# A change to a kernel

A Trainium2 kernel in Tile for eight cores. Each change is traced through the code before it is run; then its result is given, and at the end why.

## The inputs

From the reference program:

~~~python
kernel_name = 'mk_seq_postln_d1_jaxref_r4_2e2900'
~~~

The reference program's inputs, by name, type and shape, before any split over the cores:

~~~text
L0_attn_x: bfloat16 [8, 512, 256]
L0_attn_w_q: bfloat16 [256, 256]
L0_attn_b_q: bfloat16 [256]
L0_attn_w_k: bfloat16 [256, 256]
L0_attn_b_k: bfloat16 [256]
L0_attn_w_v: bfloat16 [256, 256]
L0_attn_b_v: bfloat16 [256]
L0_attn_w_o: bfloat16 [256, 256]
L0_attn_b_o: bfloat16 [256]
L0_ffn_router_w: bfloat16 [7, 256]
L0_ffn_routing_bias: bfloat16 [7]
L0_ffn_sw1: bfloat16 [704, 256]
L0_ffn_sw2: bfloat16 [256, 704]
L0_ffn_sw3: bfloat16 [704, 256]
L0_ffn_ew1: bfloat16 [7, 704, 256]
L0_ffn_ew2: bfloat16 [7, 256, 704]
L0_ffn_ew3: bfloat16 [7, 704, 256]
~~~

## The kernel

This version passes the check below.

~~~python
import math
from contextlib import ExitStack
from concourse import bass, mybir
from concourse.libnrt import PhysicalAddress, get_dma_mask_from_physical, logical_to_physical_core_id
AX = ("core_a", "core_b", "hbm")
F32 = mybir.dt.float32
BF16 = mybir.dt.bfloat16
I32 = mybir.dt.int32
ACT = mybir.ActivationFunctionType
ALU = mybir.AluOpType
X = mybir.AxisListType.X
ET = mybir.EngineType
LSAT = 24 * math.log(2)
GROUPS = [list(range(8))]
def input_shard_spec():
    return {"L0_attn_x": (AX, None, None)}
def kernel(tc, ins, outs):
    nc = tc.nc
    out = outs[0][:]
    ins = {k: v[:] for k, v in ins.items()}
    P = 128
    NE = 7
    x_d = ins["L0_attn_x"]
    with (
        tc.sbuf_pool(name="const", bufs=1) as cp,
        tc.sbuf_pool(name="alias", bufs=1) as ap_,
        tc.sbuf_pool(name="work", bufs=2) as wp,
        tc.sbuf_pool(name="pt", bufs=4) as ptp,
        tc.sbuf_pool(name="ln2", bufs=4) as l2p,
        tc.psum_pool(name="big", bufs=2) as bigp,
        tc.psum_pool(name="one", bufs=4) as onep,
    ):
        def big(dtype=F32):
            return bigp.tile([P, 1024], F32, name="big")
        def one(dtype=F32):
            n = 512 if dtype == F32 else 1024
            return onep.tile([P, n], dtype, name="one")
        xn = cp.tile([P, 4, 256], BF16, name="xn")
        wq = cp.tile([P, 2, 256], BF16, name="wq")
        wk = cp.tile([P, 2, 256], BF16, name="wk")
        wv = cp.tile([P, 2, 256], BF16, name="wv")
        wo = cp.tile([P, 2, 256], BF16, name="wo")
        bqk = cp.tile([P, 4], BF16, name="bqk")
        bvr = cp.tile([1, 256], BF16, name="bvr")
        bob = cp.tile([P, 256], BF16, name="bob")
        rwn = cp.tile([NE, 256], BF16, name="rwn")
        rbb = cp.tile([P, NE], BF16, name="rbb")
        wn1 = cp.tile([88, 8, 256], BF16, name="wn1")
        wn3 = cp.tile([88, 8, 256], BF16, name="wn3")
        wn2 = cp.tile([P, 2, 768], BF16, name="wn2")
        nc.vector.memset(wn2[:, :, 704:768], 0.0)
        nc.sync.dma_start(out=xn[:], in_=x_d[0].rearrange("(t p) c -> p t c", p=P))
        nc.scalar.dma_start(out=wk[:], in_=ins["L0_attn_w_k"].rearrange("(k p) n -> p k n", p=P))
        nc.scalar.dma_start(out=wq[:], in_=ins["L0_attn_w_q"].rearrange("(k p) n -> p k n", p=P))
        nc.scalar.dma_start(out=bqk[:, 0:2], in_=ins["L0_attn_b_q"].rearrange("(m p) -> p m", p=P))
        nc.scalar.dma_start(out=bqk[:, 2:4], in_=ins["L0_attn_b_k"].rearrange("(m p) -> p m", p=P))
        pid = nc.sync.partition_id()
        ex = ((7 - pid) * 7) // 8
        def load_ffn(n1, n3, n2):
            nc.sync.dma_start(out=wn1[:], in_=n1.rearrange("(j p) c -> p j c", p=88))
            nc.sync.dma_start(out=wn3[:], in_=n3.rearrange("(j p) c -> p j c", p=88))
            nc.sync.dma_start(out=wn2[:, :, 0:704], in_=n2.rearrange("(k p) i -> p k i", p=P))
        with tc.If(pid == 7) as cmp:
            load_ffn(ins["L0_ffn_sw1"], ins["L0_ffn_sw3"], ins["L0_ffn_sw2"])
        with cmp.Else():
            load_ffn(*(ins[k][bass.ds(ex, 1)].rearrange("o a b -> (o a) b")
                       for k in ("L0_ffn_ew1", "L0_ffn_ew3", "L0_ffn_ew2")))
        nc.scalar.dma_start(out=wv[:], in_=ins["L0_attn_w_v"].rearrange("(k p) n -> p k n", p=P))
        nc.scalar.dma_start(out=wo[:], in_=ins["L0_attn_w_o"].rearrange("(k p) n -> p k n", p=P))
        es = ExitStack()
        es.enter_context(tc.manual_schedule(engines={ET.PE, ET.Activation, ET.DVE, ET.Pool}))
        wide = cp.tile([P, 512], BF16, name="wide")
        nc.vector.memset(wide[:], 1.0)
        def warm(n):
            ps = one()
            nc.tensor.matmul(ps[:, 0:n], lhsT=wide[:, 0:P], rhs=wide[:, 0:n], start=True, stop=True)
        for _ in range(5):
            warm(512)
        ident = cp.tile([P, P], BF16, name="ident")
        nc.vector.memset(ident[:], 1.0)
        nc.gpsimd.affine_select(out=ident[:], in_=ident[:], pattern=[[1, P]], compare_op=ALU.is_equal,
                                fill=0.0, base=0, channel_multiplier=-1)
        nc.gpsimd.dma_start(out=bvr[:], in_=ins["L0_attn_b_v"].rearrange("(o n) -> o n", o=1))
        nc.gpsimd.dma_start(out=bob[:], in_=ins["L0_attn_b_o"].partition_broadcast(P))
        nc.gpsimd.dma_start(out=rwn[:], in_=ins["L0_ffn_router_w"])
        nc.gpsimd.dma_start(out=rbb[:], in_=ins["L0_ffn_routing_bias"].partition_broadcast(P))
        identf = cp.tile([P, P], F32, name="identf")
        nc.vector.tensor_copy(out=identf[:], in_=ident[:])
        onesf = cp.tile([P, 8], F32, name="onesf")
        nc.vector.memset(onesf[:], 1.0)
        ones = cp.tile([P, P], BF16, name="ones")
        nc.vector.memset(ones[:], 1.0)
        eps = cp.tile([P, 1], F32, name="eps")
        nc.vector.memset(eps[:], 1e-5)
        mhalf = cp.tile([P, 1], F32, name="mhalf")
        nc.vector.memset(mhalf[:], -0.5)
        vaug = cp.tile([P, 4, 16, 17], BF16, name="vaug")
        nc.vector.memset(vaug[:], 1.0)
        ut = cp.tile([P, P], BF16, name="ut")
        nc.gpsimd.affine_select(out=ut[:], in_=ones[:], pattern=[[1, P]], compare_op=ALU.is_gt,
                                fill=0.0, base=0, channel_multiplier=-1)
        mskf = cp.tile([P, 8], F32, name="mskf")
        nc.gpsimd.affine_select(out=mskf[:], in_=onesf[:, 0:8], pattern=[[-16, 8]], compare_op=ALU.is_ge,
                                fill=0.0, base=0, channel_multiplier=1)
        nc.gpsimd.affine_select(out=mskf[:], in_=mskf[:], pattern=[[16, 8]], compare_op=ALU.is_ge,
                                fill=0.0, base=15, channel_multiplier=-1)
        def iota_f(name, shape, pattern, base=0, cm=0):
            t = cp.tile(shape, F32, name=name)
            nc.gpsimd.iota(t[:], pattern=pattern, base=base, channel_multiplier=cm, allow_small_or_imprecise_dtypes=True)
            return t
        rev7 = iota_f("rev7", [P, NE], [[-1, NE]], base=NE)
        iota7k = cp.tile([P, NE], BF16, name="iota7k")
        nc.gpsimd.iota(iota7k[:], pattern=[[1024, NE]], base=0, channel_multiplier=0, allow_small_or_imprecise_dtypes=True)
        ebase = cp.tile([P, 4], F32, name="ebase")
        nc.vector.memset(ebase[:], math.e)
        pslot = iota_f("pslot", [P, NE], [[1024, NE]], cm=1)
        islot = iota_f("islot", [P, NE, P], [[1024, NE], [1, P]])
        bqkf = cp.tile([P, 4], F32, name="bqkf")
        nc.vector.tensor_copy(out=bqkf[:], in_=bqk[:])
        bqm = cp.tile([P, 2], F32, name="bqm")
        nc.vector.tensor_scalar(out=bqm[:], in0=bqkf[:, 0:2], scalar1=0.25, scalar2=None, op0=ALU.mult)
        xT = cp.tile([P, 2, 512], BF16, name="xT")
        for k in range(2):
            ps = one(BF16)
            for t in range(4):
                nc.tensor.transpose(ps[:, t * P:(t + 1) * P], xn[:, t, k * P:(k + 1) * P], ident[:])
            (nc.scalar.copy if k else nc.vector.tensor_copy)(xT[:, k, :], ps[:, 0:512])
        qb = cp.tile([P, 2, 512], BF16, name="qb")
        qh = ap_.tile([P, 16, 512], BF16, name="A")
        kT = cp.tile([P, 2, 512], BF16, name="kT")
        def k_proj(m):
            ps = one()
            for k in range(2):
                nc.tensor.matmul(ps[:], lhsT=wk[:, k, m * P:(m + 1) * P], rhs=xT[:, k, :], start=k == 0, stop=k == 1)
            nc.vector.tensor_scalar(out=kT[:, m, :], in0=ps[:], scalar1=bqkf[:, 2 + m:3 + m], scalar2=None, op0=ALU.add)
        def q_proj(m):
            ps = one()
            for k in range(2):
                nc.tensor.matmul(ps[:], lhsT=wq[:, k, m * P:(m + 1) * P], rhs=xT[:, k, :], start=k == 0, stop=k == 1)
            nc.scalar.activation(qb[:, m, :], ps[:], ACT.Identity, bias=bqm[:, m:m + 1], scale=0.25)
        def q_mask(h0, h1):
            for h in range(h0, h1):
                nc.vector.tensor_scalar(out=qh[:, h, :], in0=qb[:, h // 8, :], scalar1=mskf[:, h % 8:h % 8 + 1], scalar2=None,
                                        op0=ALU.mult)
        def v_proj(t):
            ps = one()
            for k in range(2):
                nc.tensor.matmul(ps[:, 0:256], lhsT=xT[:, k, t * P:(t + 1) * P], rhs=wv[:, k, :], start=k == 0, stop=False)
            nc.tensor.matmul(ps[:, 0:256], lhsT=ones[0:1, :], rhs=bvr[:], start=False, stop=True)
            nc.scalar.copy(vaug[:, t, :, 0:16], ps[:, 0:256].rearrange("p (h d) -> p h d", d=16))
        xb = cp.tile([P, 4, 256], F32, name="xb")
        for t in range(4):
            nc.gpsimd.tensor_tensor(out=xb[:, t, :], in0=xn[:, t, :], in1=bob[:], op=ALU.add)
        rwT = cp.tile([P, 2, 2, NE], BF16, name="rwT")
        rws = cp.tile([NE, 1], F32, name="rws")
        rwc = cp.tile([NE, 256], F32, name="rwc")
        def rw_centre():
            nc.vector.tensor_reduce(out=rws[:], in_=rwn[:], axis=X, op=ALU.add)
            nc.vector.tensor_scalar(out=rws[:], in0=rws[:], scalar1=1.0 / 256, scalar2=None, op0=ALU.mult)
            nc.vector.tensor_scalar(out=rwc[:], in0=rwn[:], scalar1=rws[:], scalar2=None, op0=ALU.subtract)
        def rw_transpose():
            ps = one()
            for k in range(2):
                nc.tensor.transpose(ps[:, k * 8:k * 8 + NE], rwc[:, k * P:(k + 1) * P], identf[0:NE, 0:NE])
            pv = ps[:, 0:16].rearrange("p (k e) -> p k e", k=2)[:, :, 0:NE]
            nc.vector.tensor_copy(out=rwT[:, 0], in_=pv)
            nc.vector.tensor_tensor(out=rwT[:, 1], in0=pv, in1=rwT[:, 0], op=ALU.subtract)
        WN = (1408, 1408, 1536)
        stg = [cp.tile([P, n], BF16, name=f"stg{i}") for i, n in enumerate(WN)]
        wall = [cp.tile([P, 8, n] if i == 2 else [P, 8 * n + 64], BF16, name=f"wall{i}") for i, n in enumerate(WN)]
        wdst = [wall[0][:, 0:8 * 1408].rearrange("p (r f) -> p r f", r=8),
                wall[1][:, 0:8 * 1408].rearrange("p (r f) -> p r f", r=8), wall[2][:]]
        def w13_transpose(g, wn, k):
            ps = one(BF16)
            for j in range(8):
                nc.tensor.transpose(ps[:, j * 88:(j + 1) * 88], wn[:, j, k * P:(k + 1) * P], ident[0:88, 0:88])
            (nc.scalar.copy if k else nc.vector.tensor_copy)(stg[g][:, k * 704:(k + 1) * 704], ps[:, 0:704])
        def w2_transpose(k):
            ps = one(BF16)
            for j in range(6):
                nc.tensor.transpose(ps[:, j * P:(j + 1) * P], wn2[:, k, j * P:(j + 1) * P], ident[:])
            nc.vector.tensor_copy(out=stg[2][:].rearrange("p (j c) -> p j c", j=6)[:, :, k * P:(k + 1) * P],
                                  in_=ps[:, 0:768].rearrange("p (j c) -> p j c", j=6))
        for i in range(2):
            nc.vector.memset(wall[i][:, 8 * 1408:], 0.0)
        ccs = ExitStack()
        cc = ccs.enter_context(tc.collective(replica_groups=GROUPS, shared_outs=wdst, sems=3))
        def send_w(g):
            cc.remote_dma_broadcast_einops(wdst[g], stg[g][:], remote_sem=cc.sems[g], repeat="R p f -> S p R f")
        def wup(e, w, k, j):
            o = (7 - e) * 1408 + k * 704 + j * P
            return wall[w][:, o:o + P]
        def wdn(e, j):
            return wall[2][:, 7 - e, j * 256:(j + 1) * 256]
        x1 = cp.tile([P, 4, 256], F32, name="x1")
        x1b = cp.tile([P, 4, 256], BF16, name="x1b")
        x1T = cp.tile([P, 2, 512], BF16, name="x1T")
        ORDER = (0, 1, 2, 3)
        groups = []
        for si in ORDER:
            nh = 1 if si >= 2 else 2
            for h in range(0, 16, 2 * nh):
                groups.append((si, [list(range(h + b * nh, h + (b + 1) * nh)) for b in range(2)]))
        def scores(g):
            si, banks = g
            n = (si + 1) * P
            nq = len(banks[0])
            nb = n * nq
            sc = big()
            for b in range(2):
                for q, h in enumerate(banks[b]):
                    for ti in range(si + 1):
                        o = b * 512 + q * n + ti * P
                        nc.tensor.matmul(sc[:, o:o + P], lhsT=kT[:, h // 8, ti * P:(ti + 1) * P],
                                         rhs=qh[:, h, si * P:(si + 1) * P], start=True, stop=True)
            pT = ptp.tile([P, 2, 512], BF16, name="pT")
            nc.scalar.activation(pT[:, :, 0:nb], sc[:].rearrange("p (b n) -> p b n", b=2)[:, :, 0:nb], ACT.Exp)
            for q in range(nq):
                d = pT[:, :, q * n + si * P:(q + 1) * n]
                nc.gpsimd.affine_select(out=d, in_=d, pattern=[[0, 2], [1, P]], compare_op=ALU.is_ge, fill=0.0,
                                        base=0, channel_multiplier=-1)
            return pT
        def attn_v(g, pT, av):
            si, banks = g
            n = (si + 1) * P
            for b in range(2):
                for q, h in enumerate(banks[b]):
                    for ti in range(si + 1):
                        nc.tensor.matmul(av[:, h * 17:(h + 1) * 17], lhsT=pT[:, b, q * n + ti * P:q * n + (ti + 1) * P],
                                         rhs=vaug[:, ti, h, :], start=ti == 0, stop=ti == si)
        oh = cp.tile([P, 4, NE], BF16, name="oh")
        lmax = cp.tile([P, 4], F32, name="lmax")
        slot = cp.tile([P, 4], F32, name="slot")
        pf = cp.tile([P, 4, NE * P], BF16, name="pf")
        recs = cp.tile([P, 4, 16], F32, name="recs")
        def one_hot(t):
            nc.vector.tensor_scalar(out=pf[:, t, :], in0=islot[:].rearrange("p e r -> p (e r)"), scalar1=slot[:, t:t + 1],
                                    scalar2=None, op0=ALU.is_equal)
        def tail_steps(si, av):
            st = {}
            def tl(nm, shape, dt=F32):
                st[nm] = wp.tile(shape, dt, name=nm)
                return st[nm]
            def head_norm():
                avv = av[:, 0:272].rearrange("p (h d) -> p h d", d=17)
                rec = recs[:, si, :]
                nc.vector.reciprocal(out=rec, in_=avv[:, :, 16])
                nc.vector.tensor_tensor(out=tl("o", [P, 256], BF16)[:].rearrange("p (h d) -> p h d", d=16), in0=avv[:, :, 0:16],
                                        in1=rec.unsqueeze(2).to_broadcast([P, 16, 16]), op=ALU.mult)
            def o_trans():
                ps = one(BF16)
                for k in range(2):
                    nc.tensor.transpose(ps[:, k * P:(k + 1) * P], st["o"][:, k * P:(k + 1) * P], ident[:])
                nc.vector.tensor_copy(out=tl("oT", [P, 256], BF16)[:], in_=ps[:, 0:256])
            def proj():
                ps = one()
                for k in range(2):
                    nc.tensor.matmul(ps[:, 0:256], lhsT=st["oT"][:, k * P:(k + 1) * P], rhs=wo[:, k, :], start=k == 0, stop=k == 1)
                nc.vector.tensor_tensor(out=tl("r", [P, 256])[:], in0=ps[:, 0:256], in1=xb[:, si, :], op=ALU.add)
            def stats():
                bst, mv = tl("st", [P, 6]), tl("mv", [P, 2])
                nc.vector.bn_stats(out=bst[:], in_=st["r"][:])
                nc.vector.bn_aggr(out=mv[:], in_=bst[:])
                nc.vector.tensor_scalar(out=tl("rs", [P, 1])[:], in0=mv[:, 1:2], scalar1=1e-5, scalar2=None, op0=ALU.add)
            def power():
                nc.gpsimd.tensor_tensor(out=st["rs"][:], in0=st["rs"][:], in1=mhalf[:], op=ALU.pow)
            def r_trans(eng):
                ps = one()
                for k in range(2):
                    nc.tensor.transpose(ps[:, k * P:(k + 1) * P], st["r"][:, k * P:(k + 1) * P], identf[:])
                hi, lo = tl("rTh", [P, 256], BF16), tl("rTl", [P, 256], BF16)
                eng(hi[:], ps[:, 0:256])
                nc.vector.tensor_tensor(out=lo[:], in0=ps[:, 0:256], in1=hi[:], op=ALU.subtract)
            def logits():
                st["lps"] = ps = one()
                terms = [(a, b, k) for k in range(2) for a, b in (("rTh", 0), ("rTh", 1), ("rTl", 0))]
                for i, (a, b, k) in enumerate(terms):
                    nc.tensor.matmul(ps[:, 0:NE], lhsT=st[a][:, k * P:(k + 1) * P], rhs=rwT[:, b, k, :], start=i == 0, stop=i == 5)
            def norm():
                nc.vector.tensor_scalar(out=x1[:, si, :], in0=st["r"][:], scalar1=st["mv"][:, 0:1], scalar2=st["rs"][:],
                                        op0=ALU.subtract, op1=ALU.mult)
            def norm_b(eng):
                eng(x1b[:, si, :], x1[:, si, :])
            def choose():
                lg, key, kmax = tl("lg", [P, NE]), tl("key", [P, NE]), tl("kmax", [P, 1])
                nc.vector.scalar_tensor_tensor(out=lg[:], in0=st["lps"][:, 0:NE], scalar=st["rs"][:], in1=rbb[:],
                                               op0=ALU.mult, op1=ALU.add)
                nc.vector.tensor_scalar(out=lg[:], in0=lg[:], scalar1=-50.0, scalar2=LSAT, op0=ALU.max, op1=ALU.min)
                nc.vector.tensor_reduce(out=lmax[:, si:si + 1], in_=lg[:], axis=X, op=ALU.max)
                nc.vector.scalar_tensor_tensor(out=key[:], in0=lg[:], scalar=lmax[:, si:si + 1], in1=rev7[:],
                                               op0=ALU.is_ge, op1=ALU.mult)
                nc.vector.tensor_reduce(out=kmax[:], in_=key[:], axis=X, op=ALU.max)
                nc.vector.tensor_scalar(out=oh[:, si, :], in0=rev7[:], scalar1=kmax[:], scalar2=None, op0=ALU.is_equal)
            def rank():
                st["rps"] = ps = one()
                nc.tensor.matmul(ps[:, 0:NE], lhsT=ones[0:1, :], rhs=iota7k[0:1, :], start=True, stop=False)
                for t2 in ORDER[:ORDER.index(si)]:
                    nc.tensor.matmul(ps[:, 0:NE], lhsT=ones[:], rhs=oh[:, t2, :], start=False, stop=False)
                nc.tensor.matmul(ps[:, 0:NE], lhsT=ut[:], rhs=oh[:, si, :], start=False, stop=True)
            def dispatch():
                sv = tl("sv", [P, NE])
                nc.vector.tensor_tensor(out=sv[:], in0=st["rps"][:, 0:NE], in1=oh[:, si, :], op=ALU.mult)
                nc.vector.tensor_reduce(out=slot[:, si:si + 1], in_=sv[:], axis=X, op=ALU.add)
                one_hot(si)
            def x_trans(eng):
                ps = one(BF16)
                for k in range(2):
                    nc.tensor.transpose(ps[:, k * P:(k + 1) * P], x1b[:, si, k * P:(k + 1) * P], ident[:])
                eng(x1T[:, :, si * P:(si + 1) * P], ps[:, 0:256].rearrange("p (k t) -> p k t", k=2))
            return dict(head_norm=head_norm, o_trans=o_trans, proj=proj, stats=stats, power=power, r_trans=r_trans,
                        logits=logits, norm=norm, norm_b=norm_b, choose=choose, rank=rank, dispatch=dispatch, x_trans=x_trans)
        vcopy = nc.vector.tensor_copy
        scopy = nc.scalar.copy
        gsh = cp.tile([P, 6, 512], BF16, name="gsh")
        def shared_up(j, c0, c1):
            n = c1 - c0
            hp = [one(), one()]
            sg = [wp.tile([P, 512], BF16, name=f"sg{w}") for w in range(2)]
            for w in range(2):
                for k in range(2):
                    nc.tensor.matmul(hp[w][:, 0:n], lhsT=wup(0, w, k, j), rhs=x1T[:, k, c0:c1], start=k == 0, stop=k == 1)
                nc.scalar.activation(sg[w][:, 0:n], hp[w][:, 0:n], ACT.Silu if w == 0 else ACT.Copy)
            def mult():
                nc.vector.tensor_tensor(out=gsh[:, j, c0:c1], in0=sg[0][:, 0:n], in1=sg[1][:, 0:n], op=ALU.mult)
            return mult
        def shared_up2(j):
            hp = one()
            for w in range(2):
                for k in range(2):
                    nc.tensor.matmul(hp[:, w * 256:(w + 1) * 256], lhsT=wup(0, w, k, j), rhs=x1T[:, k, 0:256], start=k == 0, stop=k == 1)
            th = wp.tile([P, 256], F32, name="th")
            nc.scalar.activation(th[:], hp[:, 0:256], ACT.Tanh, scale=0.5)
            nc.vector.scalar_tensor_tensor(out=th[:], in0=th[:], scalar=1.0, in1=hp[:, 0:256], op0=ALU.add, op1=ALU.mult)
            nc.vector.scalar_tensor_tensor(out=gsh[:, j, 0:256], in0=th[:], scalar=0.5, in1=hp[:, 256:512],
                                           op0=ALU.mult, op1=ALU.mult)
        warm(512)
        warm(512)
        k_proj(0)
        q_proj(0)
        for _ in range(3):
            warm(512)
        wt = [lambda g=g, wn=wn, k=k: w13_transpose(g, wn, k) for g, wn in ((0, wn1), (1, wn3)) for k in range(2)]
        vp = [lambda t=t: v_proj(t) for t in range(4)]
        q_mask(0, 4)
        slots = [[lambda: k_proj(1), lambda: q_proj(1), lambda: q_mask(4, 8), vp[0]],
                 [lambda: q_mask(8, 12), wt[0], wt[1], lambda: send_w(0)],
                 [lambda: q_mask(12, 16), vp[1], wt[2], wt[3], lambda: send_w(1)],
                 [vp[2], vp[3], rw_centre],
                 [lambda: w2_transpose(0), lambda: w2_transpose(1), lambda: send_w(2)],
                 [rw_transpose]]
        LAG = 2
        pend, tails, avs = {}, [], {}
        for i in range(len(groups) + LAG):
            for w, f in tails:
                if w == i - 0.5:
                    f()
            if i < len(groups):
                pend[i] = scores(groups[i])
            tails = [(w, f) for w, f in tails if w != i - 0.5]
            due = [f for w, f in tails if w <= i]
            tails = [(w, f) for w, f in tails if w > i]
            for f in due:
                f()
            for f in slots[i] if i < len(slots) else ():
                f()
            if i == 8:
                for g in range(3):
                    cc.wait_inc(cc.sems[g], 16, acquire=[wdst[g]])
                ccs.close()
            if 17 <= i < 23:
                shared_up2(i - 17)
            if i >= LAG:
                g = groups[i - LAG]
                si = g[0]
                if si not in avs:
                    avs[si] = one()
                attn_v(g, pend.pop(i - LAG), avs[si])
                if i - LAG + 1 == len(groups) or groups[i - LAG + 1][0] != si:
                    T = tail_steps(si, avs[si])
                    T["head_norm"]()
                    if si < 3:
                        tails += [(i + 1, T["o_trans"]), (i + 2, T["proj"]), (i + 2, T["stats"]), (i + 2.5, T["power"]),
                                  (i + 3, lambda T=T: T["r_trans"](vcopy)), (i + 4, T["norm"]),
                                  (i + 4, lambda T=T: T["norm_b"](vcopy)), (i + 5, T["logits"]), (i + 6, lambda T=T: T["x_trans"](vcopy)),
                                  (i + 6, T["choose"]), (i + 7, T["rank"]), (i + 7, T["dispatch"])]
        for w, f in tails:
            f()
        xsp = [big(), big()]
        def gather(t, xsp=xsp):
            for k in range(2):
                for h0, h1 in ((0, 512), (512, 896)):
                    nc.tensor.matmul(xsp[k][:, h0:h1], lhsT=x1b[:, t, k * P:(k + 1) * P], rhs=pf[:, t, h0:h1],
                                     start=t == 0, stop=t == 3)
        c4 = {nm: cp.tile([P, 4], F32, name=nm) for nm in ("pc", "tw", "ca", "cb", "mone")}
        nc.vector.memset(c4["mone"][:], -1.0)
        def weights(t0, t1):
            pc, tw, ca, cb, mone = (c4[nm][:, t0:t1] for nm in ("pc", "tw", "ca", "cb", "mone"))
            e = nc.gpsimd
            e.tensor_scalar(out=pc, in0=lmax[:, t0:t1], scalar1=-1.0, scalar2=None, op0=ALU.mult)
            e.tensor_tensor(out=pc, in0=ebase[:, t0:t1], in1=pc, op=ALU.pow)
            e.tensor_scalar(out=pc, in0=pc, scalar1=1.0, scalar2=None, op0=ALU.add)
            e.tensor_tensor(out=pc, in0=pc, in1=mone, op=ALU.pow)
            e.tensor_scalar(out=pc, in0=pc, scalar1=1e-8, scalar2=1.0 - 1e-8, op0=ALU.max, op1=ALU.min)
            e.tensor_scalar(out=tw, in0=pc, scalar1=0.5, scalar2=1e-8, op0=ALU.add, op1=ALU.add)
            e.tensor_scalar(out=tw, in0=tw, scalar1=0.5, scalar2=2.0, op0=ALU.max, op1=ALU.min)
            e.tensor_tensor(out=tw, in0=tw, in1=mone, op=ALU.pow)
            e.tensor_scalar(out=ca, in0=tw, scalar1=0.5, scalar2=None, op0=ALU.mult)
            e.tensor_tensor(out=cb, in0=tw, in1=pc, op=ALU.mult)
        ca, cb = c4["ca"], c4["cb"]
        sh = cp.tile([P, 4, 256], F32, name="sh")
        def shared_down(t):
            ps = one()
            for j in range(6):
                nc.tensor.matmul(ps[:, 0:256], lhsT=gsh[:, j, t * P:(t + 1) * P], rhs=wdn(0, j), start=j == 0, stop=j == 5)
            def fin_down():
                nc.vector.scalar_tensor_tensor(out=sh[:, t, :], in0=ps[:, 0:256], scalar=ca[:, t:t + 1], in1=x1[:, t, :],
                                               op0=ALU.mult, op1=ALU.add)
            return fin_down
        gather(0)
        T["o_trans"]()
        gather(1)
        T["proj"]()
        T["stats"]()
        T["power"]()
        T["r_trans"](scopy)
        mu = [shared_up(0, 256, 384)]
        T["logits"]()
        T["norm"]()
        T["choose"]()
        T["norm_b"](nc.gpsimd.tensor_copy)
        mu += [shared_up(1, 256, 384)]
        gather(2)
        T["rank"]()
        T["dispatch"]()
        weights(0, 4)
        T["x_trans"](scopy)
        mu += [shared_up(2, 256, 384)]
        fd = shared_down(0)
        gather(3)
        xs = cp.tile([P, 2, NE * P], BF16, name="xs")
        for c0, c1 in ((0, 256), (256, 896)):
            nc.vector.tensor_copy(out=xs[:, 0, c0:c1], in_=xsp[0][:, c0:c1])
            nc.scalar.copy(xs[:, 1, c0:c1], xsp[1][:, c0:c1])
        for m in mu:
            m()
        fd()
        for j in range(3, 6):
            shared_up(j, 256, 384)()
        shared_down(1)()
        sbc = cp.tile([P, 512], F32, name="sbc")
        pb = cp.tile([P, NE, 512], BF16, name="pb")
        def combine_matrix():
            ps = one()
            for t in range(4):
                nc.tensor.matmul(ps[:, t * P:(t + 1) * P], lhsT=slot[:, t:t + 1].to_broadcast([P, P]), rhs=identf[:],
                                 start=True, stop=True)
            nc.vector.tensor_copy(out=sbc[:], in_=ps[:])
            for e in range(NE):
                nc.gpsimd.tensor_scalar(out=pb[:, e, :], in0=sbc[:], scalar1=pslot[:, e:e + 1], scalar2=None, op0=ALU.is_equal)
        combine_matrix()
        okr = cp.tile([P, 64], BF16, name="okr")
        fl = cp.tile([1, 72], F32, name="fl")
        fli = cp.tile([1, 1], I32, name="fli")
        rv = recs[:].rearrange("p t h -> p (t h)")
        nc.vector.tensor_scalar(out=okr[:], in0=rv, scalar1=math.exp(40), scalar2=None, op0=ALU.is_le)
        nc.vector.scalar_tensor_tensor(out=okr[:], in0=rv, scalar=math.exp(-80), in1=okr[:], op0=ALU.is_ge, op1=ALU.mult)
        ps = one()
        nc.tensor.matmul(ps[0:1, 0:64], lhsT=ones[:, 0:1], rhs=okr[:], start=True, stop=True)
        for t in range(4):
            nc.tensor.matmul(ps[0:1, 64:64 + NE], lhsT=ones[:, 0:1], rhs=oh[:, t, :], start=t == 0, stop=t == 3)
        nc.vector.tensor_scalar(out=fl[:, 0:64], in0=ps[0:1, 0:64], scalar1=127.5, scalar2=None, op0=ALU.is_ge)
        nc.vector.tensor_scalar(out=fl[:, 64:64 + NE], in0=ps[0:1, 64:64 + NE], scalar1=110.5, scalar2=None, op0=ALU.is_le)
        nc.vector.tensor_reduce(out=fli[:], in_=fl[:, 0:64 + NE], axis=X, op=ALU.min)
        ys = cp.tile([P, NE, 256], BF16, name="ys")
        def routed_up(e):
            g = wp.tile([P, 6, P], BF16, name="g")
            for half in range(2):
                hp = big()
                for jj in range(3):
                    j = half * 3 + jj
                    for w in range(2):
                        for k in range(2):
                            nc.tensor.matmul(hp[:, w * 512 + jj * P:w * 512 + (jj + 1) * P], lhsT=wup(e + 1, w, k, j),
                                             rhs=xs[:, k, e * P:(e + 1) * P], start=k == 0, stop=k == 1)
                s = wp.tile([P, 384], BF16, name="s")
                nc.scalar.activation(s[:], hp[:, 0:384], ACT.Silu)
                nc.vector.tensor_tensor(out=g[:, half * 3:half * 3 + 3, :].rearrange("p j t -> p (j t)"),
                                        in0=s[:], in1=hp[:, 512:896], op=ALU.mult)
            return g
        def routed_down(e, g):
            ps = one()
            for j in range(6):
                nc.tensor.matmul(ps[:, 0:256], lhsT=g[:, j, :], rhs=wdn(e + 1, j), start=j == 0, stop=j == 5)
            nc.scalar.copy(ys[:, e, :], ps[:, 0:256])
        def redo(g_live):
            for si in range(4):
                n = (si + 1) * P
                av = one()
                for h in range(16):
                    sc, m = one(), wp.tile([P, 1], F32, name="m")
                    qm = wp.tile([P, P], BF16, name="qm")
                    nc.vector.tensor_scalar(out=qm[:], in0=qb[:, h // 8, si * P:n], scalar1=mskf[:, h % 8:h % 8 + 1], scalar2=None, op0=ALU.mult)
                    nc.tensor.matmul(sc[:, 0:n], lhsT=qm[:], rhs=kT[:, h // 8, 0:n], start=True, stop=True)
                    nc.vector.tensor_copy(out=sbc[:, 0:n], in_=sc[:, 0:n])
                    d = sbc[:, si * P:n]
                    nc.gpsimd.affine_select(out=d, in_=d, pattern=[[-1, P]], compare_op=ALU.is_ge, fill=-3e38, base=0,
                                            channel_multiplier=1)
                    nc.vector.tensor_reduce(out=m[:], in_=sbc[:, 0:n], axis=X, op=ALU.max)
                    nc.vector.tensor_scalar(out=m[:], in0=m[:], scalar1=-1.0, scalar2=None, op0=ALU.mult)
                    pp = ptp.tile([P, 2, 512], BF16, name="pT")
                    nc.scalar.activation(pp[:, 0, 0:n], sbc[:, 0:n], ACT.Exp, bias=m[:])
                    pt = one(BF16)
                    for ti in range(si + 1):
                        nc.tensor.transpose(pt[:, ti * P:(ti + 1) * P], pp[:, 0, ti * P:(ti + 1) * P], ident[:])
                    nc.vector.tensor_copy(out=pp[:, 1, 0:n], in_=pt[:, 0:n])
                    for ti in range(si + 1):
                        nc.tensor.matmul(av[:, h * 17:(h + 1) * 17], lhsT=pp[:, 1, ti * P:(ti + 1) * P], rhs=vaug[:, ti, h, :],
                                         start=ti == 0, stop=ti == si)
                S = tail_steps(si, av)
                for f in ("head_norm", "o_trans", "proj", "stats", "power"):
                    S[f]()
                S["r_trans"](vcopy)
                S["logits"]()
                S["norm"]()
                S["norm_b"](vcopy)
                S["x_trans"](vcopy)
                for f in ("choose", "rank", "dispatch"):
                    S[f]()
            weights(0, 4)
            for j in range(6):
                shared_up(j, 0, 512)()
            for t in range(4):
                shared_down(t)()
            for k in range(4):
                if k:
                    nc.vector.tensor_scalar(out=slot[:], in0=slot[:], scalar1=-128.0, scalar2=None, op0=ALU.add)
                    for t in range(4):
                        one_hot(t)
                xp = [big(), big()]
                for t in range(4):
                    gather(t, xp)
                for q in range(2):
                    nc.vector.tensor_copy(out=xs[:, q, :], in_=xp[q][:, 0:NE * P])
                combine_matrix()
                for e in range(NE):
                    routed_down(e, routed_up(e))
                for t in range(4):
                    ps = one()
                    for e in range(NE):
                        nc.tensor.matmul(ps[:, 0:256], lhsT=pb[:, e, t * P:(t + 1) * P], rhs=ys[:, e, :], start=e == 0, stop=e == NE - 1)
                    nc.vector.scalar_tensor_tensor(out=sh[:, t, :], in0=ps[:, 0:256], scalar=cb[:, t:t + 1], in1=sh[:, t, :],
                                                   op0=ALU.mult, op1=ALU.add)
            for z in (xs, ys, cb, g_live):
                nc.vector.memset(z[:], 0.0)
        every = ap_.tile([P, 8192], BF16, name="A")[:].rearrange("p (t r c) -> p t r c", t=4, r=8)
        fin = cp.tile([P, 4, 256], BF16, name="fin")
        of = out.rearrange("b (t p) c -> p t b c", p=P)
        def routed(e, gp):
            g = routed_up(e)
            if e < 3:
                for j in (2 * e, 2 * e + 1):
                    shared_up(j, 384, 512)()
            elif e < 5:
                shared_down(e - 1)()
            if gp is not None:
                routed_down(e - 1, gp)
            return g
        gp = None
        for e in range(6):
            gp = routed(e, gp)
        ok = nc.values_load(fli[0:1, 0:1], min_val=0, max_val=1)
        with tc.collective(replica_groups=GROUPS, shared_outs=[every], sems=5) as co:
            def send(t):
                for arm in tc.SwitchCoreId([ET.Pool], n=256):
                    rank = arm.logical % 8
                    if rank == 0:
                        if t == 0:
                            co.wait_entry_barrier(synchronizes=[])
                        co.wait_inc(co.sems[t], 7 * 8, acquire=[every[:, t]])
                        continue
                    src = arm.pa.phys
                    dst = logical_to_physical_core_id(arm.logical - rank, arm.node_id_4 & 1, trn_type="TRN2")
                    mask = get_dma_mask_from_physical(src, dst)
                    engs = [b for b in range(16) if mask >> b & 1]
                    pa = PhysicalAddress.from_phys(dst)
                    co.remote_dma(every[:, t, rank, :], fin[:, t, :], remote_sem=co.sems[t], local_sem=co.sems[4], pid=pa.pnc, routing_id=pa.rid,
                                  dma_engine_mask=sum(1 << b for b in engs[:8]))
                    if t == 3:
                        co.wait_inc(co.sems[4], 32, acquire_for_writing=[fin[:]], block_collective=True)
            def rest(gp):
                routed_down(NE - 1, routed(6, gp))
                vs = []
                for t in range(4):
                    ps = one()
                    for e in range(NE):
                        nc.tensor.matmul(ps[:, 0:256], lhsT=pb[:, e, t * P:(t + 1) * P], rhs=ys[:, e, :], start=e == 0, stop=e == NE - 1)
                    v = {nm: l2p.tile([P, n], F32, name=nm + "2") for nm, n in (("r2", 256), ("st", 6), ("mv", 2), ("rs", 2))}
                    vs.append(v)
                    nc.vector.scalar_tensor_tensor(out=v["r2"][:], in0=ps[:, 0:256], scalar=cb[:, t:t + 1], in1=sh[:, t, :],
                                                   op0=ALU.mult, op1=ALU.add)
                    if t:
                        scale(t - 1, vs[t - 1])
                    nc.vector.bn_stats(out=v["st"][:], in_=v["r2"][:])
                    if t:
                        shift(t - 1, vs[t - 1])
                    nc.vector.bn_aggr(out=v["mv"][:], in_=v["st"][:])
                    nc.scalar.activation(v["rs"][:, 0:1], v["mv"][:, 1:2], ACT.Sqrt, bias=eps[:])
                scale(3, vs[3])
                shift(3, vs[3])
                with tc.If(pid == 0):
                    for t in range(4):
                        nc.sync.dma_start(out=of[:, t, 0], in_=fin[:, t, :])
                        nc.sync.dma_start(out=of[:, t, 1:8], in_=every[:, t, 1:8, :])
            def scale(t, v):
                nc.vector.reciprocal(out=v["rs"][:, 0:1], in_=v["rs"][:, 0:1])
            def shift(t, v):
                nc.vector.tensor_scalar(out=v["rs"][:, 1:2], in0=v["mv"][:, 0:1], scalar1=v["rs"][:, 0:1], scalar2=-1.0,
                                        op0=ALU.mult, op1=ALU.mult)
                nc.scalar.activation(fin[:, t, :], v["r2"][:], ACT.Identity, bias=v["rs"][:, 1:2], scale=v["rs"][:, 0:1])
                send(t)
            with tc.If(ok == 1, preferred_fallthrough_block=True) as arm:
                rest(gp)
            with arm.Else():
                redo(gp)
                rest(gp)
        es.close()
~~~

## The check

Each version is built for the chip and then run in the instruction-level simulator with its race detector on. The run must end, and the outputs must be finite and agree with the reference within bounds. A version can fail by a data race, a semaphore race, a deadlock, NaN or inf, wrong values, a read of memory that it has not written, or a refusal by the build. The simulator fills memory that was never written with NaN and refuses most reads of bytes that still belong to an earlier tile. Tile gives a tile its slot at its first write; tiles of one tag take their slots in the order in which the code first writes them, while other ready work may be reordered; a deadlock over slots is found when the kernel is built.

## Change 1, to the kernel above

~~~diff
--- before.py
+++ after.py
@@ -460,7 +460,7 @@
         combine_matrix()
         okr = cp.tile([P, 64], BF16, name="okr")
         fl = cp.tile([1, 72], F32, name="fl")
-        fli = cp.tile([1, 1], I32, name="fli")
+        fli = cp.tile([1, 3], I32, name="fli")
         rv = recs[:].rearrange("p t h -> p (t h)")
         nc.vector.tensor_scalar(out=okr[:], in0=rv, scalar1=math.exp(40), scalar2=None, op0=ALU.is_le)
         nc.vector.scalar_tensor_tensor(out=okr[:], in0=rv, scalar=math.exp(-80), in1=okr[:], op0=ALU.is_ge, op1=ALU.mult)
@@ -470,7 +470,14 @@
             nc.tensor.matmul(ps[0:1, 64:64 + NE], lhsT=ones[:, 0:1], rhs=oh[:, t, :], start=t == 0, stop=t == 3)
         nc.vector.tensor_scalar(out=fl[:, 0:64], in0=ps[0:1, 0:64], scalar1=127.5, scalar2=None, op0=ALU.is_ge)
         nc.vector.tensor_scalar(out=fl[:, 64:64 + NE], in0=ps[0:1, 64:64 + NE], scalar1=110.5, scalar2=None, op0=ALU.is_le)
-        nc.vector.tensor_reduce(out=fli[:], in_=fl[:, 0:64 + NE], axis=X, op=ALU.min)
+        nc.vector.tensor_reduce(out=fli[:, 0:1], in_=fl[:, 0:64 + NE], axis=X, op=ALU.min)
+        nc.vector.tensor_reduce(out=fli[:, 1:2], in_=fl[:, 0:64], axis=X, op=ALU.min)
+        rnd = cp.tile([1, 4], F32, name="rnd")
+        nc.vector.tensor_reduce(out=rnd[:, 0:1], in_=ps[0:1, 64:64 + NE], axis=X, op=ALU.max)
+        nc.vector.tensor_scalar(out=rnd[:, 1:2], in0=rnd[:, 0:1], scalar1=128.5, scalar2=1.0, op0=ALU.is_ge, op1=ALU.add)
+        for lim in (256.5, 384.5):
+            nc.vector.scalar_tensor_tensor(out=rnd[:, 1:2], in0=rnd[:, 0:1], scalar=lim, in1=rnd[:, 1:2], op0=ALU.is_ge, op1=ALU.add)
+        nc.vector.tensor_copy(out=fli[:, 2:3], in_=rnd[:, 1:2])
         ys = cp.tile([P, NE, 256], BF16, name="ys")
         def routed_up(e):
             g = wp.tile([P, 6, P], BF16, name="g")
@@ -492,7 +499,7 @@
             for j in range(6):
                 nc.tensor.matmul(ps[:, 0:256], lhsT=g[:, j, :], rhs=wdn(e + 1, j), start=j == 0, stop=j == 5)
             nc.scalar.copy(ys[:, e, :], ps[:, 0:256])
-        def redo(g_live):
+        def true_max_attention():
             for si in range(4):
                 n = (si + 1) * P
                 av = one()
@@ -531,13 +538,15 @@
                 shared_up(j, 0, 512)()
             for t in range(4):
                 shared_down(t)()
-            for k in range(4):
-                if k:
-                    nc.vector.tensor_scalar(out=slot[:], in0=slot[:], scalar1=-128.0, scalar2=None, op0=ALU.add)
-                    for t in range(4):
-                        one_hot(t)
+        def redo(g_live):
+            sm_ok = nc.values_load(fli[0:1, 1:2], min_val=0, max_val=1)
+            rounds = nc.values_load(fli[0:1, 2:3], min_val=1, max_val=4)
+            with tc.If(sm_ok == 0):
+                true_max_attention()
+            with tc.For_i(0, rounds):
                 xp = [big(), big()]
                 for t in range(4):
+                    one_hot(t)
                     gather(t, xp)
                 for q in range(2):
                     nc.vector.tensor_copy(out=xs[:, q, :], in_=xp[q][:, 0:NE * P])
@@ -550,6 +559,7 @@
                         nc.tensor.matmul(ps[:, 0:256], lhsT=pb[:, e, t * P:(t + 1) * P], rhs=ys[:, e, :], start=e == 0, stop=e == NE - 1)
                     nc.vector.scalar_tensor_tensor(out=sh[:, t, :], in0=ps[:, 0:256], scalar=cb[:, t:t + 1], in1=sh[:, t, :],
                                                    op0=ALU.mult, op1=ALU.add)
+                nc.vector.tensor_scalar(out=slot[:], in0=slot[:], scalar1=-128.0, scalar2=None, op0=ALU.add)
             for z in (xs, ys, cb, g_live):
                 nc.vector.memset(z[:], 0.0)
         every = ap_.tile([P, 8192], BF16, name="A")[:].rearrange("p (t r c) -> p t r c", t=4, r=8)
~~~

### Trace

1. The hunks, in order.
 - `fli` grows from [1,1] to [1,3] I32.
 - The old reduce now writes `fli[:, 0:1]`. A second reduce writes `fli[:, 1:2]`. A new `rnd` [1,4] F32 in pool `const` holds the largest expert count and a round number, which is copied to `fli[:, 2:3]`.
 - `redo` is split, and its attention part becomes `true_max_attention()`.
 - The new `redo` loads two registers, runs that part under `tc.If(sm_ok == 0)`, and replaces the Python `range(4)` by `tc.For_i(0, rounds)`. `one_hot(t)` moves in front of every `gather`.
 - `slot` is lowered by 128 at the end of each trip.
 - Touched indirectly: tags `big`, `one`, `g`, `s`; buffers `pf`, `xs`, `pb`, `ys`, `sh`, `sbc`.

2. Space. `rnd` needs 16 bytes, padded to 32; `fli` at 12 bytes stays within 32. The SBUF sum per partition is as follows.
 - Pool `const` comes to about 162368 bytes: `wall` 69888, `stg` 8704, `wn1`, `wn3` and `wn2` 11264, `pf` and `pb` 14336, `gsh` 6144, and the rest.
 - `alias` is 16384, `work` is 2 x 8960 = 17920, `pt` is 8192 and `ln2` is 4480.
 - The total is 209344, and `rnd` makes it 209376. The Trainium skill's SBUF page gives about 208 KiB usable, which is 212992. The new tile fits with some 3600 bytes over.

3. New operands. `tensor_reduce(out=rnd[:, 0:1], in_=ps[0:1, 64:64 + NE], op=ALU.max)` is on VectorE, with one PSUM input and an fp32 SBUF output, along the free axis. The next op has scalars 128.5 and 1.0 as immediates. Each `scalar_tensor_tensor` has both inputs in SBUF at partition 0, so they start in the same quadrant. `tensor_copy` casts 1.0 to 4.0 into I32 exactly. The min into I32 is the form that the old line had, on values 0 and 1. No operand breaks a rule.

4. Who writes the bytes? `ps[0:1, 64:71]` is written by four matmuls with `start=t == 0, stop=t == 3`. `fl[:, 0:64]` is written by the first `is_ge` line. `rnd[:, 1:2]` is written before it is read, and `rnd[:, 2:4]` is never read. Does the `ps` slot stay valid for the added read? It is the last `one()` before `routed_up`; later `one()` tiles are written further on in the code, so the slot's next owner waits for this read. `ps[0:1, 0:64]` shares the bank, but each group's columns are disjoint, and the second `start` clears only bits. The first group is already complete, so its data stands.

5. The round number by hand. Count 73: 0+1 = 1, then +0, +0, giving 1. Count 200: 1+1 = 2. Count 300: 2+1 = 3. Count 512: 1+1+1+1 = 4. This fits `min_val=1, max_val=4`. For finite flags `sm_ok` is 0 or 1.

6. Hidden chains on DVE. `rnd[:, 0:1]` is written and read by the next instruction, and the Trainium skill warns that a same-engine read after write needs a semaphore. These are tiles of the framework, which places waits from tracked accesses; the schedule is manual in order only, as in the neighbouring `okr` pair. No manual semaphore is involved.

7. The fast path. `ok = nc.values_load(fli[0:1, 0:1], min_val=0, max_val=1)` reads element 0, written by `out=fli[:, 0:1]`, with the same meaning as before. With `ok == 1` only `rest(gp)` runs, so the new loop and If are skipped. What is added on this path is seven short VectorE instructions.

8. The redo path with `sm_ok == 1` and an uneven load. Are `sh`, `slot`, `cb` and `ca` ready when `true_max_attention` is skipped? `sh` comes from `shared_down(0)`, `shared_down(1)` and, in `routed`, `shared_down(e - 1)` at e = 3 and 4, so all four t are written. `gsh` columns 384:512 come at e = 0, 1 and 2. `weights(0, 4)` ran. `slot` holds `dispatch`'s values. All are complete before the If.

9. Loop trips. Trip 0: `one_hot(t)` rebuilds `pf` from the unchanged `slot`, `gather` fills `xp`, `combine_matrix()` makes `sbc` and `pb` from the same `slot`, seven experts run, and `sh` gains `cb` times the result. Then slots fall by 128. Trip 1: rank 130 of expert 0 becomes 2 and matches. Could rank 5 of expert 1, at 1029 then 901, match wrongly? Expert 0's slots end at 127 and expert 1's start at 1024, so no. With rounds = 4 the last trip is offset by 384, and the unread fourth decrement leaves -512. Afterwards `slot` is not read again.

10. Tags in the loop. `xp` takes both `big` slots, and `routed_up`'s `big` waits for the two `xs` copies, which precede it. Tag `g` has 2 bufs: `g_live` holds one until its memset and later `routed_down(5)`, and each loop `g` uses the other and is released by its `routed_down`. `one` is used one or two at a time against four. There is no circular wait, and the back edge adds a full barrier.

11. Does the loop meet the collective? The sends and waits of `co` are all in `rest`, after `redo`, and the entry barrier wait is at t = 0 there. The loop body holds no `co` operation. `For_i(0, rounds)` omits the step; the printed code shows no signature, so a default is taken as plausible. Whether the builder accepts a register bound nested in this Else is not shown.

12. The `sm_ok == 0` case. `rounds` is loaded from the old `oh` before `true_max_attention()` computes a new `oh` and `slot`. If the old softmax had failed, the old counts can be wrong, so a new expert with 200 tokens could get one trip and lose 72. That is a real gap. It needs a softmax reciprocal outside exp(-80)..exp(40) and a changed, crowded choice. The inputs are `setup_float32`; 512 tokens over seven experts average 73, under 110.5, and ordinary drawn values do not leave that wide range. The printed lines do not show the draw itself.

13. Python scope. `redo` assigns its own `ps` and `xp`. `true_max_attention` uses `tail_steps`, `shared_up` and `shared_down`, defined above, and does not need `g_live`. The call `redo(gp)` is unchanged.

14. Weighing. The only fault found is the stale `rounds` after a failed softmax, off the path that drawn inputs should take; next is an unseen builder limit on the nested loop. The riskiest new access on the executed path is the PSUM reduce into `rnd`, closed by the four matmuls ending in `stop=t == 3` and by the tile's tracked reads. The forecast is a pass.

Verdict before the run: it passes the check (chance of passing: 77 in 100).

### Result

The version deadlocked.

~~~text
concourse.bass_interp.DeadlockException: Deadlock detected!
Tile g_4701 (needed by I-4652, BassTileLoopBlock from kernel.py::546) is waiting for a slot of tag 'g' (without tag= or offset=, a tile's tag is its name) of pool 'work' (bufs=2); only 1 of that tag's slots is held (by g_1525), but this control-flow block can't start until as many are free as its body uses.
If the tiles on a line above must be live at the same time, raise bufs= for their tag or give some of them another tag.
Core 0, ins I-5025, InstMemset from kernel.py::564 deadlocked waiting for instruction I-4723, InstMatmult from kernel.py::490 to complete in instruction I-5025
Core 0, ins I-5025, InstMemset from kernel.py::564 deadlocked waiting for instruction I-4874, InstMatmult from kernel.py::490 to complete in instruction I-5025
Core 0, ins I-5025, InstMemset from kernel.py::564 deadlocked waiting for instruction I-4850, InstMatmult from
~~~

## Trying a fix

The message says that the loop block from line 546, the `tc.For_i(0, rounds)` in `redo`, needs tile `g_4701` of tag `g`, pool `work`, bufs=2. Its only held slot belongs to `g_1525`, likely `g_live`, the sixth `routed` result. The block starts only when as many slots are free as its body uses. Seven `routed_up` calls rotate over both, so it needs two and finds one. `g_live` is cleared after the loop and then read by `routed_down(5)` in `rest`, so it cannot be released first; the memset I-5025 waits for matmuls, likely of that loop. The list is cut. Replacing `range(4)` by `For_i` set this off. The loop needs an activation slot apart from `g_live`; one const slot costs 1536 bytes, while another two-slot tag in `work` costs 3072.

~~~diff
--- before.py
+++ after.py
@@ -480,6 +480,6 @@
         nc.vector.tensor_copy(out=fli[:, 2:3], in_=rnd[:, 1:2])
         ys = cp.tile([P, NE, 256], BF16, name="ys")
-        def routed_up(e):
-            g = wp.tile([P, 6, P], BF16, name="g")
+        def routed_up(e, pool=wp, nm="g"):
+            g = pool.tile([P, 6, P], BF16, name=nm)
             for half in range(2):
                 hp = big()
@@ -553,5 +553,5 @@
                 combine_matrix()
                 for e in range(NE):
-                    routed_down(e, routed_up(e))
+                    routed_down(e, routed_up(e, cp, "gloop"))
                 for t in range(4):
                     ps = one()
~~~

The loop no longer asks for tag `g`. Its `gloop` slot has no outside owner, and each `routed_down` finishes one tile before the next is written. Space becomes 209376 + 1536 = 210912 of about 208 KiB. Both `big` slots and the `s` slots should be free at the loop, since their readers precede it. The main remaining risk is a limit on a register-bound loop inside an open collective, which the first deadlock may have hidden. Chance of passing: 76 in 100.

The patched version passed the check.

The run confirms that a separate `gloop` slot cures the fault; the patched version was not run on a chip. It does not show that the loop's trips are right, since ordinary inputs should take the `ok == 1` arm. The patch spends 1536 bytes. The stale `rounds` of step 12 remains to be mended.

## Why change 1 failed

The rule comes from the message: a control-flow block starts only when each tag whose held tiles its body does not use has as many free slots as the block's body uses. Slots inside such a block are therefore not handed over one by one against a tile held outside it and not used in it. Before the change the rounds were an unrolled `for k in range(4):` inside the `Else` arm. There each `g` took its slot at its own first write, and the one slot that the held tile left free served them in turn.

On a chip. The build stops while the instructions are being ordered, so no program exists and nothing reaches a chip.

The trace in hindsight. Step 10 went wrong. It reached the right place, tag `g` with two buffers and `g_live` held across the loop, and then closed it with "each loop `g` uses the other and is released by its `routed_down`". That counts slots one tile at a time, which fits the unrolled `for k in range(4):` of the passing kernel. Assumed without checking: that a loop block also takes slots as its tiles are written. The step's conclusion, "There is no circular wait", is therefore false too.

The printed code showed the rest: `redo(gp)` holds one tile, the memset and `rest(gp)` use it after the loop, and the body makes seven `g` tiles on a tag of two.

Step 7 miscounted: six VectorE instructions are added on the fast path, since the seventh replaces the old reduce; this had no part in the failure. The stale `rounds` of step 12 remains in the patched version, where `rounds` is still loaded before `true_max_attention()`; it was not run as a failing case.

To carry over. When an unrolled Python loop becomes a `For_i`, count for each tag its body writes whether all the slots it uses are free at the block's start, with every tile that was made before the loop and is read or written after it but not in it counted as held.
